# Reordering the phase A prologue (input statistics, first normalisations, mask gate) and pulling the first quantisation steps and the down scale earlier

A Trainium2 kernel in raw Bass, reviewed for correctness before it was run.

## The reference

~~~python
import numpy as np
import jax
import jax.numpy as jnp
def _softmax(x, axis=-1):
    return jax.nn.softmax(x, axis=axis)
def _gelu(x):
    return jax.nn.gelu(x, approximate=True)
def _silu(x):
    return jax.nn.silu(x)
def _sigmoid(x):
    return jax.nn.sigmoid(x)
def _layernorm(x, axis=-1, eps=1e-05):
    m = jnp.mean(x, axis=axis, keepdims=True)
    v = jnp.var(x, axis=axis, keepdims=True)
    return (x - m) / jnp.sqrt(v + eps)
def _scatter_add(tgt, idx, src, axis=0):
    return tgt.at[idx].add(src)
def _segment_sum(src, seg, n):
    return jax.ops.segment_sum(src, seg, n)
kernel_name = 'mk_flamingo_gated_d2_seqx_r8_effa5f'
def setup_inputs(seed: int=0):
    np.random.seed(seed)
    _w = jnp.asarray
    def _rec_inputs():
        import jax
        import jax.numpy as jnp
        _rk = jax.random.key(seed)
        x = -0.000125 + 0.9999 * jax.random.normal(jax.random.fold_in(_rk, 1), (8, 128, 256), jnp.float32)
        _lenS = 128 - jax.random.randint(jax.random.fold_in(_rk, 7), (8,), 0, max(1, 128 // 4) + 1, jnp.int32)
        _lenS2 = 128 - jax.random.randint(jax.random.fold_in(_rk, 8), (8,), 0, max(1, 128 // 4) + 1, jnp.int32)
        _ctx_2048P = jax.random.normal(jax.random.fold_in(_rk, 11), (8, 16, 256), jnp.float32)
        _ctx_2048c = jax.random.dirichlet(jax.random.fold_in(_rk, 511), 0.3 * jnp.ones((16,), jnp.float32), (8, 128))
        _ctx_2048t = jnp.einsum('bsk,bkd->bsd', _ctx_2048c, _ctx_2048P)
        _ctx_2048t = _ctx_2048t * jax.lax.rsqrt(jnp.mean(jnp.square(_ctx_2048t)) + 1e-12) * 0.953939
        ctx_2048 = -0.000514642 + 1.00011 * (_ctx_2048t + 0.3 * jax.random.normal(jax.random.fold_in(_rk, 611), (8, 128, 256), jnp.float32))
        _validS = jnp.arange(128)[None, :] < _lenS[:, None]
        _validS2 = jnp.arange(128)[None, :] < _lenS2[:, None]
        _causal = jnp.tril(jnp.ones((128, 128), dtype=bool))
        mask_BxS2_bk0 = jnp.logical_not(jnp.broadcast_to(_validS2[:, :], (8, 128)))
        mask_BxS2_ik0 = jnp.where(jnp.broadcast_to(_validS2[:, :], (8, 128)), 0, 1).astype(jnp.int32)
        _g = jax.random.normal(jax.random.fold_in(_rk, 9001), (2, 2), jnp.float32)
        _g = jnp.sign(_g) * jnp.maximum(jnp.abs(_g), 1.0) + (_g == 0) * 1.0
        g_xattn = _g[0]
        g_ffn = _g[1]
        return (x, ctx_2048, mask_BxS2_bk0, mask_BxS2_ik0, g_xattn, g_ffn)
    x, ctx_2048, mask_BxS2_bk0, mask_BxS2_ik0, g_xattn, g_ffn = _rec_inputs()
    def _L0_xattn_setup():
        import jax, jax.numpy as jnp
        import numpy as np
        key = jax.random.key(seed)
        k1, k2, k3 = jax.random.split(key, 3)
        B, S, D, M = (8, 256, 256, 128)
        hidden_states = jax.random.normal(k1, (B, S, D), dtype=jnp.float32)
        memory_tokens = jax.random.normal(k2, (B, M, D), dtype=jnp.float32)
        memory_mask = jax.random.randint(k3, (B, M), 0, 2).astype(jnp.bool_)
        return {'hidden_states': hidden_states, 'memory_tokens': memory_tokens, 'memory_mask': memory_mask}
    _L0_xattn_all = _L0_xattn_setup()
    _L0_xattn_in = {k: v for k, v in _L0_xattn_all.items() if k in ()}
    del _L0_xattn_all
    def _L0_ffn_setup():
        import jax, jax.numpy as jnp
        import numpy as np
        D_MODEL = 256
        D_FF = 1024
        GSIZE = 64
        ACT_BITS = 8
        QB = 2 ** (ACT_BITS - 1) - 1
        EPS = 1e-05
        def _ste(x, q):
            return x + jax.lax.stop_gradient(q - x)
        def _quant_weight_1b(w):
            scale = jnp.mean(jnp.abs(w))
            return _ste(w, jnp.sign(w) * scale)
        def _quant_act(x):
            shp = x.shape
            xg = x.reshape(shp[:-1] + (shp[-1] // GSIZE, GSIZE))
            s = jnp.clip(jnp.max(jnp.abs(xg), axis=-1, keepdims=True), EPS, None)
            q = jnp.round(jnp.clip(xg * (QB / s), -QB, QB)) * (s / QB)
            return _ste(x, q.reshape(shp))
        def _bitlinear(x, w):
            return _quant_act(x) @ _quant_weight_1b(w).T
        key = jax.random.key(seed)
        kx, k1, k2, k3 = jax.random.split(key, 4)
        x = jax.random.normal(kx, (4, 256, D_MODEL), dtype=jnp.float32)
        w1 = jax.random.normal(k1, (D_FF, D_MODEL), dtype=jnp.float32) * 0.02
        w2 = jax.random.normal(k2, (D_FF, D_MODEL), dtype=jnp.float32) * 0.02
        w3 = jax.random.normal(k3, (D_MODEL, D_FF), dtype=jnp.float32) * 0.02
        return {'x': x, 'w1': w1, 'w2': w2, 'w3': w3}
    _L0_ffn_all = _L0_ffn_setup()
    _L0_ffn_in = {k: v for k, v in _L0_ffn_all.items() if k in ('w1', 'w2', 'w3')}
    del _L0_ffn_all
    def _L1_xattn_setup():
        import jax, jax.numpy as jnp
        import numpy as np
        import math
        H = 256
        NH = 16
        HD = H // NH
        EPS_LN = 1e-05
        RES_SCALE_MAX = 0.3
        def _nan_clean(x, lim=10000.0):
            return jnp.nan_to_num(x, nan=0.0, posinf=lim, neginf=-lim)
        key = jax.random.key(seed)
        ks = jax.random.split(key, 12)
        B, S, T = (4, 256, 32)
        std = 1.0 / math.sqrt(H)
        return {'hidden_states': jax.random.normal(ks[0], (B, S, H), jnp.float32), 'audio_tokens': jax.random.normal(ks[1], (B, T, H), jnp.float32), 'attention_mask': jax.random.randint(ks[2], (B, T), 0, 2, jnp.int32), 'Wq': jax.random.normal(ks[3], (H, H), jnp.float32) * std, 'bq': jnp.zeros((H,), jnp.float32), 'Wk': jax.random.normal(ks[4], (H, H), jnp.float32) * std, 'bk': jnp.zeros((H,), jnp.float32), 'Wv': jax.random.normal(ks[5], (H, H), jnp.float32) * std, 'bv': jnp.zeros((H,), jnp.float32), 'Wo': jax.random.normal(ks[6], (H, H), jnp.float32) * std, 'bo': jnp.zeros((H,), jnp.float32), 'ln_gamma': jnp.ones((H,), jnp.float32), 'ln_beta': jnp.zeros((H,), jnp.float32), 'residual_scale': jnp.float32(0.05)}
    _L1_xattn_all = _L1_xattn_setup()
    _L1_xattn_in = {k: v for k, v in _L1_xattn_all.items() if k in ('Wq', 'bq', 'Wk', 'bk', 'Wv', 'bv', 'Wo', 'bo', 'ln_gamma', 'ln_beta', 'residual_scale')}
    del _L1_xattn_all
    def _L1_ffn_setup():
        import jax, jax.numpy as jnp
        import numpy as np
        DIM_IN = 256
        DIM_HIDDEN = 1024
        key = jax.random.key(seed)
        k_x, k_g, k_u, k_d = jax.random.split(key, 4)
        s_in = 1.0 / np.sqrt(DIM_IN)
        s_hid = 1.0 / np.sqrt(DIM_HIDDEN)
        x = jax.random.normal(k_x, (4, 256, DIM_IN), dtype=jnp.float32)
        w_gate = jax.random.uniform(k_g, (DIM_HIDDEN, DIM_IN), jnp.float32, -s_in, s_in)
        w_up = jax.random.uniform(k_u, (DIM_HIDDEN, DIM_IN), jnp.float32, -s_in, s_in)
        w_down = jax.random.uniform(k_d, (DIM_IN, DIM_HIDDEN), jnp.float32, -s_hid, s_hid)
        return {'x': x, 'w_gate': w_gate, 'w_up': w_up, 'w_down': w_down}
    _L1_ffn_all = _L1_ffn_setup()
    _L1_ffn_in = {k: v for k, v in _L1_ffn_all.items() if k in ('w_gate', 'w_up', 'w_down')}
    del _L1_ffn_all
    return {'x': x, 'ctx_2048': ctx_2048, 'mask_BxS2_bk0': mask_BxS2_bk0, 'mask_BxS2_ik0': mask_BxS2_ik0, 'g_xattn': g_xattn, 'g_ffn': g_ffn, 'L0_ffn_w1': _L0_ffn_in['w1'], 'L0_ffn_w2': _L0_ffn_in['w2'], 'L0_ffn_w3': _L0_ffn_in['w3'], 'L1_xattn_Wq': _L1_xattn_in['Wq'], 'L1_xattn_bq': _L1_xattn_in['bq'], 'L1_xattn_Wk': _L1_xattn_in['Wk'], 'L1_xattn_bk': _L1_xattn_in['bk'], 'L1_xattn_Wv': _L1_xattn_in['Wv'], 'L1_xattn_bv': _L1_xattn_in['bv'], 'L1_xattn_Wo': _L1_xattn_in['Wo'], 'L1_xattn_bo': _L1_xattn_in['bo'], 'L1_xattn_ln_gamma': _L1_xattn_in['ln_gamma'], 'L1_xattn_ln_beta': _L1_xattn_in['ln_beta'], 'L1_xattn_residual_scale': _L1_xattn_in['residual_scale'], 'L1_ffn_w_gate': _L1_ffn_in['w_gate'], 'L1_ffn_w_up': _L1_ffn_in['w_up'], 'L1_ffn_w_down': _L1_ffn_in['w_down']}
def reference(x, ctx_2048, mask_BxS2_bk0, mask_BxS2_ik0, g_xattn, g_ffn, L0_ffn_w1, L0_ffn_w2, L0_ffn_w3, L1_xattn_Wq, L1_xattn_bq, L1_xattn_Wk, L1_xattn_bk, L1_xattn_Wv, L1_xattn_bv, L1_xattn_Wo, L1_xattn_bo, L1_xattn_ln_gamma, L1_xattn_ln_beta, L1_xattn_residual_scale, L1_ffn_w_gate, L1_ffn_w_up, L1_ffn_w_down):
    import jax
    import jax.numpy as jnp
    def _L0_xattn_ref(hidden_states, memory_tokens, memory_mask):
        import jax, jax.numpy as jnp
        import numpy as np
        B, S, D = hidden_states.shape
        scale = 1.0 / jnp.sqrt(jnp.asarray(D, hidden_states.dtype))
        scores = jnp.einsum('bsd,bmd->bsm', hidden_states, memory_tokens) * scale
        neg_inf = jnp.asarray(-1e+30, scores.dtype)
        scores = jnp.where(memory_mask[:, None, :], scores, neg_inf)
        attn = jax.nn.softmax(scores, axis=-1)
        readout = jnp.einsum('bsm,bmd->bsd', attn, memory_tokens)
        valid_b = jnp.any(memory_mask, axis=-1)
        out = jnp.where(valid_b[:, None, None], readout, jnp.zeros_like(readout))
        return out
    def _L0_ffn_ref(x, w1, w2, w3):
        import jax, jax.numpy as jnp
        import numpy as np
        D_MODEL = 256
        D_FF = 1024
        GSIZE = 64
        ACT_BITS = 8
        QB = 2 ** (ACT_BITS - 1) - 1
        EPS = 1e-05
        def _ste(x, q):
            return x + jax.lax.stop_gradient(q - x)
        def _quant_weight_1b(w):
            scale = jnp.mean(jnp.abs(w))
            return _ste(w, jnp.sign(w) * scale)
        def _quant_act(x):
            shp = x.shape
            xg = x.reshape(shp[:-1] + (shp[-1] // GSIZE, GSIZE))
            s = jnp.clip(jnp.max(jnp.abs(xg), axis=-1, keepdims=True), EPS, None)
            q = jnp.round(jnp.clip(xg * (QB / s), -QB, QB)) * (s / QB)
            return _ste(x, q.reshape(shp))
        def _bitlinear(x, w):
            return _quant_act(x) @ _quant_weight_1b(w).T
        h = jax.nn.silu(_bitlinear(x, w1)) * _bitlinear(x, w2)
        return _bitlinear(h, w3)
    def _L1_xattn_ref(hidden_states, audio_tokens, attention_mask, Wq, bq, Wk, bk, Wv, bv, Wo, bo, ln_gamma, ln_beta, residual_scale):
        import jax, jax.numpy as jnp
        import numpy as np
        import math
        H = 256
        NH = 16
        HD = H // NH
        EPS_LN = 1e-05
        RES_SCALE_MAX = 0.3
        def _nan_clean(x, lim=10000.0):
            return jnp.nan_to_num(x, nan=0.0, posinf=lim, neginf=-lim)
        B, S, _ = hidden_states.shape
        T = audio_tokens.shape[1]
        hs = _nan_clean(hidden_states).astype(jnp.float32)
        at = _nan_clean(audio_tokens).astype(jnp.float32)
        def proj(x, W, b, L):
            y = x @ W.T + b
            return y.reshape(B, L, NH, HD).transpose(0, 2, 1, 3)
        q = _nan_clean(proj(hs, Wq, bq, S))
        k = _nan_clean(proj(at, Wk, bk, T))
        v = _nan_clean(proj(at, Wv, bv, T))
        scale = max(math.sqrt(HD), 1e-08)
        scores = jnp.einsum('bhsd,bhtd->bhst', q, k) / scale
        scores = jnp.clip(scores, -50.0, 50.0)
        scores = jnp.nan_to_num(scores, nan=0.0, posinf=50.0, neginf=-50.0)
        attend = (attention_mask.astype(jnp.float32) > 0.5)[:, None, None, :]
        scores = jnp.where(attend, scores, -10000.0)
        scores = jnp.clip(scores, -50.0, 50.0)
        probs = jax.nn.softmax(scores, axis=-1)
        probs = jnp.nan_to_num(probs, nan=0.0, posinf=1.0, neginf=0.0)
        probs = probs / (probs.sum(axis=-1, keepdims=True) + 1e-08)
        ctx = jnp.einsum('bhst,bhtd->bhsd', probs, v)
        ctx = ctx.transpose(0, 2, 1, 3).reshape(B, S, H)
        delta = _nan_clean(ctx @ Wo.T + bo)
        rs = jnp.clip(residual_scale, 0.0, RES_SCALE_MAX)
        delta = rs * delta
        mu = delta.mean(axis=-1, keepdims=True)
        var = jnp.mean((delta - mu) ** 2, axis=-1, keepdims=True)
        delta = (delta - mu) / jnp.sqrt(var + EPS_LN) * ln_gamma + ln_beta
        return delta
    def _L1_ffn_ref(x, w_gate, w_up, w_down):
        import jax, jax.numpy as jnp
        import numpy as np
        DIM_IN = 256
        DIM_HIDDEN = 1024
        gate = jnp.einsum('bsd,hd->bsh', x, w_gate)
        up = jnp.einsum('bsd,hd->bsh', x, w_up)
        gated = jax.nn.silu(gate) * up
        return jnp.einsum('bsh,dh->bsd', gated, w_down)
    x = x + jnp.tanh(g_xattn[0]) * _L0_xattn_ref(_layernorm(x, axis=-1), ctx_2048, mask_BxS2_bk0)
    x = x + jnp.tanh(g_ffn[0]) * _L0_ffn_ref(_layernorm(x, axis=-1), L0_ffn_w1, L0_ffn_w2, L0_ffn_w3)
    x = x + jnp.tanh(g_xattn[1]) * _L1_xattn_ref(_layernorm(x, axis=-1), ctx_2048, mask_BxS2_ik0, L1_xattn_Wq, L1_xattn_bq, L1_xattn_Wk, L1_xattn_bk, L1_xattn_Wv, L1_xattn_bv, L1_xattn_Wo, L1_xattn_bo, L1_xattn_ln_gamma, L1_xattn_ln_beta, L1_xattn_residual_scale)
    x = x + jnp.tanh(g_ffn[1]) * _L1_ffn_ref(_layernorm(x, axis=-1), L1_ffn_w_gate, L1_ffn_w_up, L1_ffn_w_down)
    return x
_drawn_inputs = setup_inputs
def setup_inputs(seed=0):
    import zlib
    import numpy as np
    out = dict(_drawn_inputs(seed))
    spreads = {'g_ffn': (-1.0, 0.6),
     'L1_xattn_bq': (0.0, 0.279),
     'L1_xattn_bk': (0.0, 0.8),
     'L1_xattn_bv': (0.0, 0.1),
     'L1_xattn_bo': (0.0, 0.1),
     'L1_xattn_ln_gamma': (1.0, 0.2),
     'L1_xattn_ln_beta': (0.0, 0.1)}
    factors = {'L0_ffn_w1': 5.587, 'L0_ffn_w2': 5.087, 'L0_ffn_w3': 5.126}
    for name, (base, spread) in spreads.items():
        noise = np.random.default_rng([zlib.crc32(name.encode()), seed]).standard_normal(out[name].shape)
        drawn = base * np.exp(spread * noise) if base else spread * noise
        out[name] = jnp.asarray(drawn.astype(out[name].dtype))
    for name, factor in factors.items():
        out[name] = (out[name] * factor).astype(out[name].dtype)
    return out
~~~

## The kernel before

This version passed the check below.

Parts that the change does not touch are left out, as marked.

~~~python
import math
from contextlib import ExitStack
import concourse.bass as bass
from concourse import mybir
P = 128
NT = 8
D = 256
DC = D // P
FF = 1024
FC = FF // P
HALF = FF // 2
GS = 64
NH = 16
HD = D // NH
HB32 = 32
CT4 = P // HB32
HPC = P // HD
TG = 512
NG = NT * P // TG
TPG = TG // P
QB = 127.0
Q_EPS = 1e-5
LN_EPS = 1e-5
NEG = 1e30
MAGIC = 1.5 * 2.0 ** 23
CLIP = 50.0
EXP_HI = math.exp(CLIP)
EXP_LO = math.exp(-CLIP)
RES_MAX = 0.3
WARMUPS = 14
KV_PARTS = (("k", 0), ("v", 0), ("k", 1), ("k", 2), ("v", 1), ("k", 3), ("v", 2), ("v", 3))
KV_AT = (1, 2, 2, 3, 4, 5, 6, 7)
SIGN_ORDER = (0, 2, 4, 6, 1, 3, 5, 7)
SIGN_AT = {3: (0, 1, 2), 4: (3, 4), 5: (5, 6), 6: (7, 8), 7: (9, 10, 11)}
ABS_AT = {3: (0, 1), 4: (2, 3), 5: (4,), 6: (5, 6), 7: (7,)}
# ... lines 36 to 39 left out
ALU = mybir.AluOpType
ACT = mybir.ActivationFunctionType
AX = mybir.AxisListType
# ... lines 43 to 50 left out
def gated_block(nc, x, ctx, ctx_t, mask_b, mask_i, scalars, w0_in, w3_0, wqkvo, bq, bk, bv, bo,
                gamma, beta, w1_in, wd_1, ident_in, heads_in, out):
    with ExitStack() as stack:
        def sb(name, shape, dt=F32):
            return stack.enter_context(nc.sbuf_tensor(name, shape, dt))
        def sem(name):
            return stack.enter_context(nc.semaphore(name))
        X = sb("X", [P, NT, D])
        CTX = sb("CTX", [P, NT, D])
        CTXT = sb("CTXT", [P, DC, NT * P])
        MASK8 = sb("MASK8", [P, NT, P], U8)
        KTA = sb("KTA", [P, NT, DC, P])
        MASKI = sb("MASKI", [P, NT], I32)
        SC_HI = sb("SC_HI", [P, NT])
        GATES = sb("GATES", [P, 5])
        TANHG = sb("TANHG", [P, 4])
        VG = sb("VG", [P, NT])
        ident = sb("ident", [P, P])
        HM = sb("HM", [P, HPC])
        ONES = sb("ONES", [P, P])
        WARM = sb("WARM", [P, 1])
        MHALF = sb("MHALF", [P, 1])
        WRAW = sb("WRAW", [P, 3, DC * FF])
        SGN = sb("SGN", [P, 3, DC * FF], F32R)
        ABSP = sb("ABSP", [P, NT + 4])
        ABSS = sb("ABSS", [P, 3])
        WSC = sb("WSC", [P, 3])
        WHI = sb("WHI", [P, 3, DC * FF], F32R)
        WLO = sb("WLO", [P, 3, DC * FF], F32R)
        WQK = sb("WQK", [P, 4, DC, D])
        BQ = sb("BQ", [P, DC])
        BK = sb("BK", [P, DC])
        BV = sb("BV", [P, D])
        BO = sb("BO", [P, D])
        GAM = sb("GAM", [P, D])
        BET = sb("BET", [P, D])
        RES = sb("RES", [P, 1])
        ST = sb("ST", [P, 2, 6])
        STA = sb("STA", [P, NT, 6])
        MVS = sb("MVS", [P, NT, 2])
        RSTD = sb("RSTD", [P, NT])
# ... lines 92 to 97 left out
        XH = sb("XH", [P, 2, D])
        HT = sb("HT", [P, 2, DC, P])
        QM = sb("QM", [P, 2, DC, 2, P])
        AB = QM[:].rearrange("p b c e n -> p (b c e) n")
        SM = AB[:, 0:2, :]
        NMX = sb("NMX", [P, 2])
        EX = AB[:, 2:4, :]
        SUM = sb("SUM", [P, 2])
        RC = sb("RC", [P, 1])
        RR = sb("RR", [P, 1])
        ET = AB[:, 4:6, :]
        NMB = sb("NMB", [P, NT])
        NEG1 = sb("NEG1", [P, 1])
        C127 = sb("C127", [P, 1])
        XN = sb("XN", [P, 2, D // GS, GS + 1])
        XSD = sb("XSD", [P, 2, 4])
        XR = sb("XR", [P, 4])
        XRS = sb("XRS", [P, 4])
        XV = sb("XV", [P, D // GS + 1, GS + 1])
        XW = sb("XW", [P, D + GS])
        XQ = sb("XQ", [P, 2, D])
        XQH = sb("XQH", [P, 2, DC, P], F32R)
        XQL = sb("XQL", [P, 2, DC, P], F32R)
        SIL = sb("SIL", [P, 2, HALF])
        HBQ = sb("HBQ", [P, 4, FF])
        HB = sb("HB", [P, 2, FF // GS, GS + 1])
        MASKB = HBQ[:, 0, :].rearrange("p (t n) -> p t n", t=NT)
        HSD = sb("HSD", [P, 2, FF // GS])
        HR = sb("HR", [P, 2, FF // GS])
        HQ = HBQ[:, 2:4, :]
        HQH = sb("HQH", [P, FC, P], F32R)
        HQL = sb("HQL", [P, FC, P], F32R)
        V1 = sb("V1", [P, 2, NH, HB32])
        SEL = sb("SEL", [P, 2 * CT4, HB32])
        SPREAD = sb("SPREAD", [P, 2 * DC, P])
        VA = CTX
        PAR = sb("PAR", [P, 2])
        BQM = sb("BQM", [P, DC, 2])
        PR = HBQ[:].rearrange("p (b a) n -> p b (a n)", b=2)
        RD = sb("RD", [P, P // 2])
        C_OUT = HB[:].rearrange("p b g s -> p (b g s)")[:, 0:6 * D].rearrange("p (k n) -> p k n",
                                                                              k=6)
        OT, DL, XD, PV, D1, D2 = (C_OUT[:, k, :] for k in range(6))
        HTH = SGN[:, 0, :].rearrange("p (c n) -> p c n", c=DC)
        HTL = SGN[:, 1, :].rearrange("p (c n) -> p c n", c=DC)
        GUH = SGN[:, 2, 0:2 * TG].rearrange("p (b n) -> p b n", b=2)
        GUL = SGN[:, 2, 2 * TG:4 * TG].rearrange("p (b n) -> p b n", b=2)
        SG = SIL
        GU = QM[:].rearrange("p b c e n -> p b (c e n)")
        PB = [stack.enter_context(nc.psum_tensor(f"PB{i}", [P, 512], F32)) for i in range(8)]
# ... lines 148 to 166 left out
        def head_at(h):
            c, j, e = h // HPC, h % HPC // 2, h % 2
            return j * 4 * P + (2 * c + e) * P
        ld = {n: sem("ld_" + n) for n in ("x", "x2", "ctxt", "ctxt2", "ctx", "ctx2", "mask", "small",
                                          "ident", "w0", "w0b", "w3", "qk", "kv", "bk", "bias",
                                          "w1", "wd")}
        set_act, set_dve, set_pool = sem("set_act"), sem("set_dve"), sem("set_pool")
        set_pad = sem("set_pad")
        set_a = sem("set_a")
# ... lines 176 to 243 left out
                sp.dma_start(o[i], X[:, 2 * i:2 * i + 2, :]).then_inc(stored, 16)
            sp.wait_ge(stored, 16 * NT // 2)
        @block.gpsimd
        def _(pool):
            nc.gpsimd.memset(MHALF[:], -0.5).then_inc(set_pool, 1)
            nc.gpsimd.memset(ONES[:], 1.0).then_inc(set_pool, 1)
            nc.gpsimd.memset(NEG1[:], -1.0).then_inc(set_pad, 1)
            nc.gpsimd.memset(C127[:], QB).then_inc(set_pad, 1)
            nc.gpsimd.memset(XN[:, :, :, GS:], Q_EPS).then_inc(set_pad, 1)
            nc.gpsimd.memset(HB[:, :, :, GS:], Q_EPS).then_inc(set_pad, 1)
            nc.gpsimd.memset(XV[:, D // GS:, :], 0.0).then_inc(set_pad, 1)
            nc.gpsimd.memset(V1[:], 0.0).then_inc(set_pool, 1)
            nc.gpsimd.memset(SEL[:], 0.0).then_inc(set_pool, 1)
            pool.wait_ge(set_pool, 4)
            for r in range(2 * CT4):
                nc.gpsimd.memset(SEL[:, r, r:r + 1], 1.0).then_inc(set_pool, 1)
            nc.gpsimd.memset(SEL[:, 0, 2 * CT4:], 1.0).then_inc(set_pool, 1)
            def rstd(t, m):
                pool.wait_ge(ve_ready, m + 3)
                nc.gpsimd.tensor_tensor(RSTD[:, bass.ds(t, 1)], MVS[:, bass.ds(t, 1), 1],
                                        MHALF[:], ALU.pow).then_inc(rstd_ready, 1)
            pool.wait_ge(set_pool, 1)
            for half in range(2):
                ts = slice(half * NT // 2, (half + 1) * NT // 2)
                pool.wait_ge(ve_ready, half + 1)
                nc.gpsimd.tensor_tensor(RSTD[:, ts], MVS[:, ts, 1],
                                        MHALF[:].broadcast_to([P, NT // 2]), ALU.pow
                                        ).then_inc(rstd_ready, 1)
            def norm_a(t, p):
                pool.wait_ge(xt_done, t - 1)
                pool.wait_ge(rstd_ready, 1 if t < NT // 2 else 2)
                nc.gpsimd.tensor_scalar(XH[:, p, :], X[:, t, :], MVS[:, t, 0:1],
                                        RSTD[:, t:t + 1], ALU.subtract, ALU.mult
                                        ).then_inc(ln_done, 1)
            def x_offset(t):
                nc.gpsimd.tensor_tensor(NMB[:, t:t + 1], MVS[:, t, 0:1], NEG1[:], ALU.mult
                                        ).then_inc(nm_x, 1)
                pool.wait_ge(nm_x, 2 * t + 1)
                pool.wait_ge(rstd_ready, t + 3)
                nc.gpsimd.tensor_tensor(NMB[:, t:t + 1], NMB[:, t:t + 1], RSTD[:, t:t + 1],
                                        ALU.mult).then_inc(nm_x, 1)
            def spread_rows(c, half):
                at = 4 * c + half
                rows = ident[:].rearrange("p (j s) -> p j s", s=HB32)[:, :, at:at + 3:2]
                nc.gpsimd.tensor_copy(
                    SPREAD[:, 2 * c + half, :].rearrange("p (j e d) -> p j e d", e=2, d=HD),
                    rows.unsqueeze(3).broadcast_to([P, CT4, 2, HD])).then_inc(set_spread, 1)
            x_groups = [P, D // GS, GS]
            def x_view(buf):
                return buf.rearrange("p (g s) -> p g s", s=GS)
            def x_factor(t):
                pool.wait_ge(b_xd, 5 * t + 2)
                nc.gpsimd.tensor_tensor(XRS[:], XR[:], C127[:].broadcast_to([P, D // GS]),
                                        ALU.mult).then_inc(b_xd, 1)
            def x_scale(t, p):
                x_factor(t)
                pool.wait_ge(b_xd, 5 * t + 3)
                nc.gpsimd.tensor_tensor(XV[:, 0:D // GS, 0:GS], XN[:, p, :, 0:GS],
                                        XRS[:].unsqueeze(2).broadcast_to(x_groups), ALU.mult
                                        ).then_inc(b_xd, 1)
            def x_quantised(t, p):
                pool.wait_ge(b_xd, 5 * t + 5)
                pool.wait_ge(xt_done, NT + t - 1)
                nc.gpsimd.tensor_tensor(x_view(XQ[:, p, :]), x_view(XW[:, 0:D]),
                                        XSD[:, p, :].unsqueeze(2).broadcast_to(x_groups),
                                        ALU.mult).then_inc(b_xq, 1)
            def step_a(t, p):
                if live(t + 2):
                    norm_a(t + 2, p)
                if live(t - 2):
                    rstd(t - 2, t - 2)
                    x_offset(t - 2)
                if t == 6:
                    x_scale(0, 0)
                if t == 7:
                    x_quantised(0, 0)
                    x_scale(1, 1)
            pool.wait_ge(set_pad, 5)
            for t in range(NT + 2):
                step_a(t, t % 2)
            x_quantised(1, 1)
            pool.wait_ge(ld["ident"], 16)
            for c in range(DC):
                for half in range(2):
                    spread_rows(c, half)
            def halves(buf, p, half):
                return buf[:, p, half * HALF:(half + 1) * HALF].rearrange("p (g s) -> p g s",
                                                                          s=GS)
            def spread(buf, p, half):
                g = HALF // GS
                return buf[:, p, half * g:(half + 1) * g].unsqueeze(2).broadcast_to([P, g, GS])
            def scale_h(t, p, half):
                pool.wait_ge(b_r, 2 * t + half + 1)
                h = h_part(p, half)
                nc.gpsimd.tensor_tensor(h, h, spread(HR, p, half), ALU.mult).then_inc(b_v, 1)
            def quantised_h(t, p, half):
                need(pool, b_ht, 2 * t - 3 + half)
                pool.wait_ge(b_w, 4 * t + 2 * half + 2)
                nc.gpsimd.tensor_tensor(halves(HQ, p, half), h_part(p, half),
                                        spread(HSD, p, half), ALU.mult).then_inc(b_hq, 1)
            def w_lo_slice(j):
                pool.wait_ge(w_hi, 2 * j + 2)
                for part in up_down(j):
                    nc.gpsimd.tensor_tensor(part(WLO), part(WRAW), part(WHI).bitcast(F32),
                                            ALU.subtract).then_inc(w_lo, 1)
            def step_b(t, p):
                if live(t - 1):
                    scale_h(t - 1, 1 - p, 1)
                if live(t + 2):
                    x_scale(t + 2, p)
                if live(t - 3):
                    rstd(t - 3, t - 3 + NT)
# ... lines 356 to 358 left out
                if live(t + 2):
                    x_quantised(t + 2, p)
                quantised_h(t, p, 0)
            pipeline(step_b, lag=0)
            def v_tile(t, p):
                for e in range(2):
                    need(pool, c_pv, t - 1)
                    nc.gpsimd.tensor_tensor(
# ... lines 367 to 370 left out
                        BV[:].rearrange("p (g e d) -> p g e d", e=2, d=HD)[:, :, e, :],
                        ALU.add).then_inc(c_v, 1)
            def step_c(t, p):
                if live(t - 2):
# ... lines 375 to 384 left out
                if live(t - 2):
# ... lines 386 to 388 left out
                    pool.wait_ge(c_xb, t - 1)
                    nc.gpsimd.tensor_tensor(X[:, t - 2, :], X[:, t - 2, :], D2, ALU.add
                                            ).then_inc(x_done, 1)
                if live(t):
                    pool.wait_ge(ln_done, t + 1 + NT)
                    nc.gpsimd.tensor_tensor(X[:, t, :], X[:, t, :], BET[:], ALU.add
                                            ).then_inc(c_xb, 1)
            scale_h(NT - 1, 1, 1)
# ... lines 397 to 413 left out
        def _(dve):
            def stats_sum(t, p, m):
                dve.wait_ge(x_done, m + 1)
                nc.vector.bn_stats(ST[:, p, :], X[:, t, :]).then_inc(st_done, 1)
            def stats_mean(t, p, m):
                dve.wait_ge(st_done, m + 1)
                nc.vector.bn_aggr(MVS[:, t, :], ST[:, p, :]).then_inc(mv_ready, 1)
            def stats_eps(t, m):
                dve.wait_ge(mv_ready, m + 1)
                nc.vector.tensor_scalar(MVS[:, t, 1:2], MVS[:, t, 1:2], LN_EPS, None, ALU.add
                                        ).then_inc(ve_ready, 1)
            def stats(t, p, m):
                stats_sum(t, p, m)
                stats_mean(t, p, m)
                stats_eps(t, m)
            def norm(t, p, stage):
                n = t + stage * NT
                need(dve, xt_done, n - 1)
                if stage == 0:
                    dve.wait_ge(rstd_ready, 1)
                else:
                    dve.wait_ge(rstd_ready, n - NT + 3)
                nc.vector.tensor_scalar(XH[:, p, :], X[:, t, :], MVS[:, bass.ds(t, 1), 0],
                                        RSTD[:, bass.ds(t, 1)], ALU.subtract, ALU.mult
                                        ).then_inc(ln_done, 1)
            for half in range(2):
                ts = range(half * NT // 2, (half + 1) * NT // 2)
                dve.wait_ge(ld[("x", "x2")[half]], 16)
                for t in ts:
                    nc.vector.bn_stats(STA[:, t, :], X[:, t, :]).then_inc(st_in, 1)
                for t in ts:
                    dve.wait_ge(st_in, t + 1)
                    nc.vector.bn_aggr(MVS[:, t, :], STA[:, t, :]).then_inc(mv_in, 1)
                dve.wait_ge(mv_in, ts[-1] + 1)
                th = slice(ts[0], ts[-1] + 1)
                nc.vector.tensor_scalar(MVS[:, th, 1], MVS[:, th, 1], LN_EPS, None, ALU.add
                                        ).then_inc(ve_ready, 1)
                if half == 0:
                    norm(0, 0, 0)
                    norm(1, 1, 0)
                    dve.wait_ge(ld["mask"], 16)
                    nc.vector.tensor_scalar(MASKB, MASK8[:], -1.0, NEG, ALU.add, ALU.mult
                                            ).then_inc(set_dve, 1)
            def valid_gate():
                dve.wait_ge(set_dve, 1)
                nc.vector.tensor_reduce(VG[:], MASKB, AX.X, ALU.max).then_inc(set_dve, 1)
                dve.wait_ge(set_dve, 2)
                dve.wait_ge(set_act, 1)
                nc.vector.tensor_scalar(VG[:], VG[:], -0.5, TANHG[:, 0:1], ALU.is_gt, ALU.mult
                                        ).then_inc(set_a, 1)
            def step_a(t, p):
                if live(t):
                    dve.wait_ge(a_sc, t + 1)
                    need(dve, a_ex, t - 1)
                    nc.vector.scalar_tensor_tensor(
                        out=SM[:, p, :], in0=PB[2 + p][:, 0:P], scalar=1.0 / math.sqrt(D),
                        in1=MASKB[:, t, :], op0=ALU.mult, op1=ALU.add).then_inc(a_mk, 1)
                if live(t - 1):
                    dve.wait_ge(a_ex, t)
                    nc.vector.reciprocal(RC[:], SUM[:, 1 - p:2 - p]).then_inc(a_rc, 1)
                if live(t - 1):
                    dve.wait_ge(a_rc, 2 * t - 1)
                    if t == 1:
                        dve.wait_ge(set_a, 1)
                    nc.vector.tensor_scalar(RR[:], RC[:], VG[:, t - 1:t], None, ALU.mult
                                            ).then_inc(a_rc, 1)
                if live(t):
                    dve.wait_ge(a_mk, t + 1)
                    nc.vector.tensor_reduce(NMX[:, p:p + 1], SM[:, p, :], AX.X, ALU.max,
                                            negate=True).then_inc(a_mx, 1)
                if live(t - 1):
                    dve.wait_ge(a_rc, 2 * t)
                    dve.wait_ge(a_ro, t)
                    nc.vector.scalar_tensor_tensor(
                        out=X[:, t - 1, :], in0=PB[7 - p][:, 0:D], scalar=RR[:],
                        in1=X[:, t - 1, :], op0=ALU.mult, op1=ALU.add).then_inc(x_done, 1)
                if live(t - 2):
                    stats_mean(t - 2, p, t - 2)
                if live(t - 1):
                    stats_sum(t - 1, 1 - p, t - 1)
                if live(t - 2):
                    stats_eps(t - 2, t - 2)
                if t == 0:
                    valid_gate()
                if t - 1 in KV_AT:
                    for n in range(len(KV_PARTS)):
                        if KV_AT[n] == t - 1 and KV_PARTS[n][0] == "v":
                            v_out(n)
                if t == 3:
                    dve.wait_ge(ld["w0"], 16)
                if t == 5:
                    dve.wait_ge(ld["w0b"], 16)
                for k in ABS_AT.get(t, ()):
                    nc.vector.tensor_reduce(ABSP[:, k:k + 1], flat(WRAW)[:, k * 512:(k + 1) * 512],
                                            AX.X, ALU.add, apply_absolute_value=True
                                            ).then_inc(w_abs1, 1)
                if t in (6, 7):
                    x_round(t - 6)
                if t in (5, 6):
                    x_absmax(t - 5, t - 5)
                    x_recip(t - 5)
                if t == NT:
                    lo_x(0, 0)
            dve.wait_ge(set_dve, 1)
            def v_out(n):
                i = KV_PARTS[n][1]
                dve.wait_ge(c_kv, n + 1)
                nc.vector.tensor_copy(VA[:, 2 * i:2 * i + 2, :],
                                      PB[5][:].rearrange("p (t n) -> p t n", t=2)
                                      ).then_inc(c_vo, 1)
            def x_absmax(t, p):
                dve.wait_ge(xn_done, t + 1)
                need(dve, b_xq, t - 1)
                nc.vector.tensor_reduce(XSD[:, p, :], XN[:, p, :, :], AX.X, ALU.max,
                                        apply_absolute_value=True).then_inc(b_xd, 1)
            def x_recip(t):
                dve.wait_ge(b_xd, 5 * t + 1)
                nc.vector.reciprocal(XR[:], XSD[:, t % 2, :]).then_inc(b_xd, 1)
            def x_round(t):
                dve.wait_ge(b_xd, 5 * t + 4)
                need(dve, b_xq, t)
                nc.vector.tensor_scalar(XW[:], XV[:, :, 0:GS], MAGIC, -MAGIC, ALU.add, ALU.add
                                        ).then_inc(b_xd, 1)
            def lo_x(t, p):
                dve.wait_ge(b_xh, t + 1)
                nc.vector.tensor_tensor(XQL[:, p, :, :].rearrange("p c n -> p (c n)"),
# ... lines 540 to 555 left out
            def h_absmax(t, p, half):
                dve.wait_ge(b_h, 2 * t + half + 1)
                nc.vector.tensor_reduce(HSD[:, p, h_groups(half)], HB[:, p, h_groups(half), :],
                                        AX.X, ALU.max, apply_absolute_value=True
                                        ).then_inc(b_am, 1)
            def h_recip(t, p, half):
                dve.wait_ge(b_am, 2 * t + half + 1)
                nc.vector.reciprocal(HR[:, p, h_groups(half)], HSD[:, p, h_groups(half)]
                                     ).then_inc(b_r, 1)
            def update_b(u, p):
                dve.wait_ge(b_y, 2 * u + 2)
                nc.vector.scalar_tensor_tensor(
                    out=X[:, u, :], in0=PB[7][:, 0:D], scalar=WSC[:, 2:3], in1=X[:, u, :],
                    op0=ALU.mult, op1=ALU.add).then_inc(x_done, 1)
            def lo_h(u, k):
                dve.wait_ge(b_hh, 2 * u + k + 1)
                js = slice(4 * k, 4 * k + 4)
                nc.vector.tensor_tensor(HQL[:, js, :].rearrange("p c n -> p (c n)"), PB[5 + k][:],
                                        HQH[:, js, :].rearrange("p c n -> p (c n)").bitcast(F32),
                                        ALU.subtract).then_inc(b_hl, 1)
            def down_scale():
                dve.wait_ge(wsum3, 2)
                nc.vector.tensor_scalar(WSC[:, 2:3], PB[7][:, D:D + 1], 1.0 / (D * FF * QB),
                                        TANHG[:, 2:3], ALU.mult, ALU.mult).then_inc(wsc3, 1)
            def step_b(t, p):
                u = t + 2
                if live(u):
                    x_absmax(u, p)
                    x_recip(u)
                h_product(t, p, 0)
                h_absmax(t, p, 0)
                h_recip(t, p, 0)
                if live(t - 1):
                    lo_h(t - 1, 0)
                if live(t - 2):
                    update_b(t - 2, p)
                if live(t + 1):
                    lo_x(t + 1, 1 - p)
                if live(u):
                    x_round(u)
                if live(t - 2):
                    stats_sum(t - 2, p, t - 2 + NT)
                h_product(t, p, 1)
                if live(t - 2):
                    stats_mean(t - 2, p, t - 2 + NT)
                h_absmax(t, p, 1)
                if live(t - 2):
                    stats_eps(t - 2, t - 2 + NT)
                h_recip(t, p, 1)
                if live(t - 1):
                    lo_h(t - 1, 1)
                if t == 0:
                    dve.wait_ge(w_abs, 4)
                    nc.vector.tensor_reduce(ABSS[:, 2:3], ABSP[:, NT:NT + 4], AX.X, ALU.add
                                            ).then_inc(wsum3, 1)
                if t == 1:
                    down_scale()
                prepare_c(t)
            def prepare_c(t):
                if t == 3:
                    dve.wait_ge(ld["bias"], 16 * 7)
                    nc.vector.tensor_reduce(PAR[:], HM[:].rearrange("p (j e) -> p e j", e=2), AX.X,
                                            ALU.add).then_inc(set_q, 1)
                    nc.vector.tensor_scalar(SC_HI[:], MASKI[:], 0.5, None, ALU.is_gt
                                            ).then_inc(set_dve, 1)
                    nc.vector.tensor_scalar(RES[:], GATES[:, 4:5], 0.0, RES_MAX, ALU.max, ALU.min
                                            ).then_inc(set_dve, 1)
                if t == 4:
                    dve.wait_ge(set_q, 1)
                    nc.vector.tensor_tensor(BQM[:], BQ[:].unsqueeze(2).broadcast_to([P, DC, 2]),
                                            PAR[:].unsqueeze(1).broadcast_to([P, DC, 2]), ALU.mult
                                            ).then_inc(set_q, 1)
                    dve.wait_ge(set_dve, 4)
                    nc.vector.tensor_scalar(SC_HI[:], SC_HI[:], EXP_HI, EXP_LO, ALU.mult, ALU.max
                                            ).then_inc(set_dve, 1)
                    nc.vector.tensor_scalar(BO[:], BO[:], RES[:], None, ALU.mult
                                            ).then_inc(set_dve, 1)
                if t == 5:
                    nc.vector.tensor_scalar(GAM[:], GAM[:], TANHG[:, 1:2], None, ALU.mult
                                            ).then_inc(set_dve, 1)
                    nc.vector.tensor_scalar(BET[:], BET[:], TANHG[:, 1:2], None, ALU.mult
                                            ).then_inc(set_c, 1)
                if t >= 6:
                    norm(t - 6, t - 6, 2)
            dve.wait_ge(w_abs1, NT)
            nc.vector.tensor_reduce(ABSS[:, 0:2], ABSP[:, 0:NT].rearrange("p (m k) -> p m k", m=2),
                                    AX.X, ALU.add).then_inc(wsum, 1)
            dve.wait_ge(wsum, 2)
            nc.vector.tensor_scalar(WSC[:, 0:2], PB[5][:, 0:2], 1.0 / (D * FF * QB), None, ALU.mult
                                    ).then_inc(wsc, 1)
            dve.wait_ge(wsc, 1)
            pipeline(step_b, lag=0)
            dve.wait_ge(set_dve, 7)
            lo_h(NT - 1, 0)
            update_b(NT - 2, 0)
# ... lines 651 to 678 left out
            def step_c(t, p):
# ... lines 680 to 684 left out
                if live(t + 2):
                    norm(t + 2, p, 2)
                if live(t - 3):
                    norm_d(t - 3)
# ... lines 689 to 695 left out
                if live(t):
                    dve.wait_ge(c_ex, 4 * t + 4)
                    nc.vector.tensor_scalar(PR[:, p, :], PR[:, p, :], SC_HI[:, bass.ds(t, 1)],
                                            EXP_LO, ALU.min, ALU.max).then_inc(c_p, 1)
                if live(t - 3):
                    lo_d(t - 3)
# ... lines 702 to 704 left out
                if live(t - 1):
                    dve.wait_ge(c_dl, t)
                    need(dve, c_d1, t - 1)
                    nc.vector.scalar_tensor_tensor(
                        out=DL, in0=PB[5][:, 0:D], scalar=RES[:], in1=BO[:],
                        op0=ALU.mult, op1=ALU.add).then_inc(c_de, 1)
                    dve.wait_ge(c_de, t)
                    nc.vector.bn_stats(ST2[:], DL).then_inc(c_st, 1)
# ... lines 713 to 716 left out
                    nc.vector.tensor_scalar(NM2[:], MV2[:, 0:1], -1.0, None, ALU.mult
                                            ).then_inc(c_nm, 1)
                    nc.vector.tensor_scalar(VE2[:], MV2[:, 1:2], LN_EPS, None, ALU.add
                                            ).then_inc(c_ve, 1)
                if t == NT:
# ... lines 722 to 726 left out
            def update_d(g):
                for k in range(TPG):
# ... lines 729 to 733 left out
                    nc.vector.scalar_tensor_tensor(
                        out=X[:, t, :], in0=down_bank(g, k), scalar=TANHG[:, 3:4],
                        in1=X[:, t, :], op0=ALU.mult, op1=ALU.add).then_inc(x_done, 1)
            for n in range(2, NG * FC):
                gu_d(n)
# ... lines 739 to 743 left out
                if n == 2:
                    stats(NT - 1, 1, 3 * NT - 1)
                if n >= FC and n % FC == 1:
                    update_d(n // FC - 1)
            update_d(NG - 1)
        @block.scalar
        def _(act):
            act.dma_start(GATES[:], scalars.partition_broadcast(P)).then_inc(ld["small"], 16)
            act.dma_start(MASK8[:], mask_b.partition_broadcast(P)).then_inc(ld["mask"], 16)
            act.dma_start(ident[:], ident_in).then_inc(ld["ident"], 16)
            act.wait_ge(ld["small"], 16)
# ... lines 755 to 775 left out
            def k_out(n):
# ... lines 777 to 781 left out
                nc.scalar.activation(KTA[:, 4 * g:4 * g + 4, hc, :],
                                     PB[4][:].rearrange("p (t n) -> p t n", t=4),
                                     ACT.Identity, bias=BK[:, hc:hc + 1]).then_inc(c_ko, 1)
            def norm_x(t, p):
                act.wait_ge(nm_x, 2 * t + 2)
                need(act, b_xd, 5 * (t - 2) + 4)
# ... lines 788 to 791 left out
            def step_a(t, p):
                if live(t):
                    act.wait_ge(a_mx, t + 1)
                    need(act, a_te, t - 1)
                    need(act, a_rc, 2 * t - 2)
                    nc.scalar.activation(EX[:, p, :], SM[:, p, :], ACT.Exp,
                                         bias=NMX[:, p:p + 1], accum_out=SUM[:, p:p + 1]
                                         ).then_inc(a_ex, 1)
                    act.wait_ge(a_te, t + 1)
                    need(act, a_ro, t - 1)
                    nc.scalar.copy(ET[:, p, :], PB[2 + p][:, P:2 * P]).then_inc(a_et, 1)
                if live(t + 2):
                    copy_ht(t + 2, p, p, xt_done, a_sc, a_ht)
                if t - 1 in KV_AT:
                    for n in range(len(KV_PARTS)):
                        if KV_AT[n] == t - 1 and KV_PARTS[n][0] == "k":
                            k_out(n)
                if t == 3:
                    act.wait_ge(ld["w0"], 16)
                    act.wait_ge(ld["w0b"], 16)
                if t == 6:
                    act.wait_ge(ld["w3"], 16)
                if 4 <= t <= 6:
                    norm_x(t - 4, t % 2)
                for k in SIGN_AT.get(t, ()):
                    sign_slice(k)
            def hi_x(t, p):
                act.wait_ge(xt_done, t + NT + 1)
                need(act, b_gu, 2 * (t - 1))
                nc.scalar.copy(XQH[:, p, :, :].rearrange("p c n -> p (c n)"), PB[4][:, 0:D]
                               ).then_inc(b_xh, 1)
            copy_ht(0, 0, 0, xt_done, a_sc, a_ht)
            copy_ht(1, 1, 1, xt_done, a_sc, a_ht)
            act.wait_ge(set_pad, 5)
            for t in range(NT):
                step_a(t, t % 2)
            hi_x(0, 0)
            def hi_slice(j):
                if j == 0:
                    act.wait_ge(ld["w1"], 16)
                    act.wait_ge(ld["wd"], 16)
                for part in up_down(j):
                    nc.scalar.copy(part(WHI), part(WRAW)).then_inc(w_hi, 1)
            def q_out(t):
                act.wait_ge(set_q, 2)
                act.wait_ge(c_q, t + 1)
# ... lines 838 to 860 left out
            def step_b(t, p):
# ... lines 862 to 879 left out
                if live(t + 3):
                    norm_x(t + 3, 1 - p)
                if 2 <= t <= 6:
                    hi_slice(t - 2)
# ... lines 884 to 955 left out
        def _(pe):
# ... lines 957 to 1037 left out
            def gate_up(t, p, half):
# ... lines 1039 to 1042 left out
                for m in range(2):
                    for c in range(DC):
                        for k, part in enumerate((XQH, XQL)):
                            mm = nc.tensor.matmul(
                                PB[2 * half + m][:], part[:, p, c, :], sgn(m, c, a, b),
                                start=(c == 0 and k == 0), stop=(c == DC - 1 and k == 1))
                mm.then_inc(b_gu, 1)
            def down_b(u, k):
                if u == 0 and k == 0:
                    pe.wait_ge(w_sgn, NT + 4)
                    pe.wait_ge(wsc3, 1)
# ... lines 1054 to 1056 left out
                for j in range(4 * k, 4 * k + 4):
                    for i, part in enumerate((HQH, HQL)):
                        mm = nc.tensor.matmul(PB[7][:, 0:D], part[:, j, :], sgn3(j),
                                              start=(j == 0 and i == 0),
                                              stop=(j == FC - 1 and i == 1))
                mm.then_inc(b_y, 1)
            def transpose_hq(u, p, k):
# ... lines 1064 to 1205 left out
            def gate_up_d(n):
# ... lines 1207 to 1214 left out
                for m in range(2):
                    terms = ((HTH, WHI), (HTL, WHI), (HTH, WLO))
                    for c in range(DC):
                        for i, (act_part, w_part) in enumerate(terms):
                            mm = nc.tensor.matmul(
                                PB[2 * b + m][:], wcol(w_part, m, c, j),
                                act_part[:, c, g * TG:(g + 1) * TG],
                                start=(c == 0 and i == 0), stop=(c == DC - 1 and i == 2))
                mm.then_inc(d_gu, 1)
            def down_d(n):
# ... lines 1225 to 1229 left out
                for k in range(TPG):
                    ts = slice(k * P, (k + 1) * P)
                    terms = ((GUH, WHI), (GUH, WLO), (GUL, WHI))
                    for i, (act_part, w_part) in enumerate(terms):
                        mm = nc.tensor.matmul(
                            down_bank(g, k), act_part[:, b, ts], wdown(w_part, j),
                            start=(j == 0 and i == 0 and k % 2 == 0),
                            stop=(j == FC - 1 and i == 2), skip_group_check=True)
                    if j == FC - 1 and k == 1:
                        mm.then_inc(d_sum, 1)
                mm.then_inc(d_dn, 1)
# ... lines 1241 to 1248 left out
def kernel(**inputs):
# ... lines 1250 to 1254 left out
    args = [nc.dram_tensor(n, a.shape, mybir.dt.from_np(a.dtype), kind="ExternalInput").ap()
            for n, a in arrays.items()]
    out = nc.dram_tensor("out_dram", (NT, P, D), F32, kind="ExternalOutput").ap()
# ... lines 1258 to 1290 left out
~~~

## The change

The change shortens the start of the kernel. Pool normalises tiles 2 and 3 as soon as the first half of the statistics is ready, and DVE moves the second half of the statistics behind the first score tile. The activation quantisation of tiles 0 and 1 for the next phase starts one step earlier on ACT, DVE and Pool. The down-projection weight scale is computed right after the first gate product of step 1, so that the first down matmul can start sooner.

~~~diff
--- before.py
+++ after.py
@@ -262,9 +262,9 @@
                 pool.wait_ge(ve_ready, m + 3)
                 nc.gpsimd.tensor_tensor(RSTD[:, bass.ds(t, 1)], MVS[:, bass.ds(t, 1), 1],
                                         MHALF[:], ALU.pow).then_inc(rstd_ready, 1)
             pool.wait_ge(set_pool, 1)
-            for half in range(2):
+            def half_rstd(half):
                 ts = slice(half * NT // 2, (half + 1) * NT // 2)
                 pool.wait_ge(ve_ready, half + 1)
                 nc.gpsimd.tensor_tensor(RSTD[:, ts], MVS[:, ts, 1],
                                         MHALF[:].broadcast_to([P, NT // 2]), ALU.pow
@@ -307,22 +307,24 @@
                 nc.gpsimd.tensor_tensor(x_view(XQ[:, p, :]), x_view(XW[:, 0:D]),
                                         XSD[:, p, :].unsqueeze(2).broadcast_to(x_groups),
                                         ALU.mult).then_inc(b_xq, 1)
             def step_a(t, p):
-                if live(t + 2):
+                if t in (6, 7):
+                    x_quantised(t - 6, t - 6)
+                if t in (5, 6):
+                    x_scale(t - 5, t - 5)
+                if t >= 2 and live(t + 2):
                     norm_a(t + 2, p)
                 if live(t - 2):
                     rstd(t - 2, t - 2)
                     x_offset(t - 2)
-                if t == 6:
-                    x_scale(0, 0)
-                if t == 7:
-                    x_quantised(0, 0)
-                    x_scale(1, 1)
+            half_rstd(0)
+            norm_a(2, 0)
+            norm_a(3, 1)
+            half_rstd(1)
             pool.wait_ge(set_pad, 5)
             for t in range(NT + 2):
                 step_a(t, t % 2)
-            x_quantised(1, 1)
             pool.wait_ge(ld["ident"], 16)
             for c in range(DC):
                 for half in range(2):
                     spread_rows(c, half)
@@ -435,9 +437,9 @@
                     dve.wait_ge(rstd_ready, n - NT + 3)
                 nc.vector.tensor_scalar(XH[:, p, :], X[:, t, :], MVS[:, bass.ds(t, 1), 0],
                                         RSTD[:, bass.ds(t, 1)], ALU.subtract, ALU.mult
                                         ).then_inc(ln_done, 1)
-            for half in range(2):
+            def stats_half(half):
                 ts = range(half * NT // 2, (half + 1) * NT // 2)
                 dve.wait_ge(ld[("x", "x2")[half]], 16)
                 for t in ts:
                     nc.vector.bn_stats(STA[:, t, :], X[:, t, :]).then_inc(st_in, 1)
@@ -447,21 +449,21 @@
                 dve.wait_ge(mv_in, ts[-1] + 1)
                 th = slice(ts[0], ts[-1] + 1)
                 nc.vector.tensor_scalar(MVS[:, th, 1], MVS[:, th, 1], LN_EPS, None, ALU.add
                                         ).then_inc(ve_ready, 1)
-                if half == 0:
-                    norm(0, 0, 0)
-                    norm(1, 1, 0)
-                    dve.wait_ge(ld["mask"], 16)
-                    nc.vector.tensor_scalar(MASKB, MASK8[:], -1.0, NEG, ALU.add, ALU.mult
-                                            ).then_inc(set_dve, 1)
-            def valid_gate():
-                dve.wait_ge(set_dve, 1)
-                nc.vector.tensor_reduce(VG[:], MASKB, AX.X, ALU.max).then_inc(set_dve, 1)
+            def gate_rows():
                 dve.wait_ge(set_dve, 2)
                 dve.wait_ge(set_act, 1)
                 nc.vector.tensor_scalar(VG[:], VG[:], -0.5, TANHG[:, 0:1], ALU.is_gt, ALU.mult
                                         ).then_inc(set_a, 1)
+            stats_half(0)
+            dve.wait_ge(ld["mask"], 16)
+            nc.vector.tensor_scalar(MASKB, MASK8[:], -1.0, NEG, ALU.add, ALU.mult
+                                    ).then_inc(set_dve, 1)
+            norm(0, 0, 0)
+            norm(1, 1, 0)
+            dve.wait_ge(set_dve, 1)
+            nc.vector.tensor_reduce(VG[:], MASKB, AX.X, ALU.max).then_inc(set_dve, 1)
             def step_a(t, p):
                 if live(t):
                     dve.wait_ge(a_sc, t + 1)
                     need(dve, a_ex, t - 1)
@@ -493,9 +495,10 @@
                     stats_sum(t - 1, 1 - p, t - 1)
                 if live(t - 2):
                     stats_eps(t - 2, t - 2)
                 if t == 0:
-                    valid_gate()
+                    stats_half(1)
+                    gate_rows()
                 if t - 1 in KV_AT:
                     for n in range(len(KV_PARTS)):
                         if KV_AT[n] == t - 1 and KV_PARTS[n][0] == "v":
                             v_out(n)
@@ -506,16 +509,15 @@
                 for k in ABS_AT.get(t, ()):
                     nc.vector.tensor_reduce(ABSP[:, k:k + 1], flat(WRAW)[:, k * 512:(k + 1) * 512],
                                             AX.X, ALU.add, apply_absolute_value=True
                                             ).then_inc(w_abs1, 1)
-                if t in (6, 7):
-                    x_round(t - 6)
                 if t in (5, 6):
-                    x_absmax(t - 5, t - 5)
-                    x_recip(t - 5)
+                    x_round(t - 5)
+                if t in (4, 5):
+                    x_absmax(t - 4, t - 4)
+                    x_recip(t - 4)
                 if t == NT:
                     lo_x(0, 0)
-            dve.wait_ge(set_dve, 1)
             def v_out(n):
                 i = KV_PARTS[n][1]
                 dve.wait_ge(c_kv, n + 1)
                 nc.vector.tensor_copy(VA[:, 2 * i:2 * i + 2, :],
@@ -582,8 +584,10 @@
                 if live(u):
                     x_absmax(u, p)
                     x_recip(u)
                 h_product(t, p, 0)
+                if t == 1:
+                    down_scale()
                 h_absmax(t, p, 0)
                 h_recip(t, p, 0)
                 if live(t - 1):
                     lo_h(t - 1, 0)
@@ -607,10 +611,8 @@
                 if t == 0:
                     dve.wait_ge(w_abs, 4)
                     nc.vector.tensor_reduce(ABSS[:, 2:3], ABSP[:, NT:NT + 4], AX.X, ALU.add
                                             ).then_inc(wsum3, 1)
-                if t == 1:
-                    down_scale()
                 prepare_c(t)
             def prepare_c(t):
                 if t == 3:
                     dve.wait_ge(ld["bias"], 16 * 7)
@@ -810,10 +812,10 @@
                     act.wait_ge(ld["w0"], 16)
                     act.wait_ge(ld["w0b"], 16)
                 if t == 6:
                     act.wait_ge(ld["w3"], 16)
-                if 4 <= t <= 6:
-                    norm_x(t - 4, t % 2)
+                if 3 <= t <= 5:
+                    norm_x(t - 3, (t - 3) % 2)
                 for k in SIGN_AT.get(t, ()):
                     sign_slice(k)
             def hi_x(t, p):
                 act.wait_ge(xt_done, t + NT + 1)
~~~

## The check

The check is the build for the chip, then a run in the instruction-level simulator with its race detector on. The run must end, and the outputs must be finite and agree with the reference within bounds. The ways it can end:

A. it passes
B. a data race: two accesses to the same memory (SBUF, PSUM or DRAM) that nothing orders, a PSUM bank conflict among them
C. a semaphore race: a wait that different increments can meet, or an increment or clear that is not ordered with a wait and can change what the wait sees
D. deadlock or hang: instructions wait on each other for ever, whether the build finds the cycle, the simulator stops, or the run times out
E. NaN or inf turns up in an output or on the way
F. wrong values: finite, but they differ from the reference by more than the check allows
G. a read of memory that was never written or still holds another tile's data, or an access out of bounds
H. the build refuses the kernel: no space, an operand or instruction that the hardware rules do not allow, or a check of the builder such as low-precision accumulation
I. the chip stops the program with an error

## The review, before the run

Some PE and SP code is not shown. PE is taken to wait `ln_done >= t+1` before transposing tile t, which matches `pool.wait_ge(ln_done, t + 1 + NT)` in phase C.

**`b_xd` chain.** Each tile takes five increments: absmax 5t+1, recip 5t+2, factor 5t+3, scale 5t+4, round 5t+5.
- DVE now runs absmax and recip of tile 0 at t=4. At t=5 it runs round(0), then absmax(1) and recip(1). Round(1) follows at t=6.
- Pool runs `x_scale(0)` at t=5, `x_quantised(0)` then `x_scale(1)` at t=6, and `x_quantised(1)` at t=7.
- The values stay in strict order, because round(0) precedes absmax(1) on DVE and `x_factor(1)` waits for 7.
- XV, XW, XR and XSD are each reused behind these waits. Round(1) also needs `b_xq >= 1`, which Pool gives before `x_scale(1)`. Safe.

**`norm_x` one step earlier.**
- Tiles 0, 1, 2 use buffers 0, 1, 0, as before.
- `norm_x(0)` at ACT t=3 needs `nm_x >= 2` from Pool t=2, which needs `ve_ready >= 3` from DVE t=2.
- `norm_x(2)` at ACT t=5 needs `b_xd >= 4` from the start of Pool t=5, which needs DVE t=4. No cycle.
- `norm_a(7)` now sits behind `x_scale(0)`. That adds only the tail of DVE t=4, whose new need is `xn_done >= 1` from ACT t=3.

**`ve_ready`, `rstd_ready`, MVS, RSTD.**
- `ve_ready` still counts half 0, half 1, then `stats_eps(0)` as 3. `rstd_ready` counts likewise.
- `norm_a(4)` needs `rstd_ready >= 2`, and `half_rstd(1)` precedes it.
- DVE's `stats_half(1)` writes MVS entries 4 to 7 while Pool reads entries 2 and 3. The bytes are disjoint.
- `stats_half(1)` waits for `a_sc >= 1`, which needs nothing from `half_rstd(1)`.

**`set_dve`, MASKB, VG.** The mask increments to 1 and the VG reduce to 2. The moved `dve.wait_ge(set_dve, 1)` still precedes every MASKB read. Later counts up to 7 are unchanged.

**`down_scale`.** It now waits `wsum3 >= 2` before `h_absmax(1, 1, 0)` and `h_recip`. This hangs only if PE issues the sum matmul behind work that needs something DVE issues after this wait. That PE order is not visible, so a small risk stays.

**`ln_done`, the least trusted place.** Two engines increment it at the start: DVE in `norm(0)` and `norm(1)`, then Pool from `norm_a(2)` on. PE's wait for 2, before it transposes tile 1, is meant to be met by `norm(1)`.

Before the change, Pool ran both halves of the rstd loop first. The second trip had `pool.wait_ge(ve_ready, half + 1)` with value 2. DVE made that second increment after `norm(0)` and `norm(1)` in program order, so `norm_a(2)` was ordered after `norm(1)`.

Now `norm_a(2, 0)` stands between `half_rstd(0)` and `half_rstd(1)`. Its waits are:
- `pool.wait_ge(xt_done, t - 1)` with value 1, which follows only the transpose of tile 0 and hence only `norm(0)`;
- `rstd_ready >= 1`, which Pool raised itself after `ve_ready >= 1`. DVE made that increment before either norm.

Nothing orders `norm_a(2)` after `norm(1)`. If `norm(1)` is slow, `ln_done` goes 1 from `norm(0)`, then 2 from `norm_a(2)`. PE's wait for 2 passes while XH[:, 1] is unwritten or half written.

In likely timing `norm(1)` runs right behind `norm(0)` and wins easily, so values would come out right. A detector that judges by ordering still sees two unordered increments that can each meet one wait. `norm_a(3)` adds nothing new, because it waits `xt_done >= 2` and follows `norm_a(2)` on Pool.

Shapes, dtypes and arithmetic are untouched, so numerics and build rules carry little risk.

Chances: A 0.13, B 0.06, C 0.72, D 0.05, E 0.01, F 0.01, G 0.01, H 0.01, I 0.00.

Forecast: C

## The result

The version failed with a semaphore race.

~~~text
SemaphoreRace: Pool (I-113) increments semaphore 133:ln_done from 2 to 3 and is not ordered after PE (I-1988)'s wait for it >= 2, which can be met by DVE (I-514) (incremented it to 2) and also by this update: on hardware the wait may pass after either.
~~~

## The repair

A later version passed the same check. Against the failing version:

~~~diff
--- before.py
+++ after.py
@@ -265,18 +265,19 @@
             pool.wait_ge(set_pool, 1)
             def half_rstd(half):
                 ts = slice(half * NT // 2, (half + 1) * NT // 2)
                 pool.wait_ge(ve_ready, half + 1)
                 nc.gpsimd.tensor_tensor(RSTD[:, ts], MVS[:, ts, 1],
                                         MHALF[:].broadcast_to([P, NT // 2]), ALU.pow
                                         ).then_inc(rstd_ready, 1)
             def norm_a(t, p):
                 pool.wait_ge(xt_done, t - 1)
+                pool.wait_ge(ln_done, t)
                 pool.wait_ge(rstd_ready, 1 if t < NT // 2 else 2)
                 nc.gpsimd.tensor_scalar(XH[:, p, :], X[:, t, :], MVS[:, t, 0:1],
                                         RSTD[:, t:t + 1], ALU.subtract, ALU.mult
                                         ).then_inc(ln_done, 1)
             def x_offset(t):
                 nc.gpsimd.tensor_tensor(NMB[:, t:t + 1], MVS[:, t, 0:1], NEG1[:], ALU.mult
                                         ).then_inc(nm_x, 1)
                 pool.wait_ge(nm_x, 2 * t + 1)
                 pool.wait_ge(rstd_ready, t + 3)
~~~

## Why

**What the message names.** At the start, `ln_done` is raised first by two DVE calls, `norm(0, 0, 0)` and `norm(1, 1, 0)`. After them every phase A increment comes from Pool's `norm_a`, beginning with tile 2. DVE I-514 "incremented it to 2", so it is `norm(1, 1, 0)`. Pool I-113 takes it from 2 to 3, so it is Pool's first increment, `norm_a(2, 0)`. PE I-1988 waits for 2. PE's code is left out, but the second count stands for tile 1 in `XH[:, 1]`.

**The order before the change.** Pool ran both trips of `for half in range(2):` before any `norm_a`. The second trip held `pool.wait_ge(ve_ready, half + 1)` with value 2. DVE made its second `ve_ready` increment in its own second trip. The calls `norm(0, 0, 0)` and `norm(1, 1, 0)` sat in the first trip, behind its own `ve_ready` increment. `norm_a(2)` therefore came after `norm(1)`, through a wait that served another purpose.

**The order after the change.** Pool runs `half_rstd(0)`, `norm_a(2, 0)`, `norm_a(3, 1)`, `half_rstd(1)`. `norm_a(2, 0)` itself has two waits:
- `pool.wait_ge(xt_done, t - 1)` with value 1 follows the transpose of tile 0, and so only `norm(0)`.
- `pool.wait_ge(rstd_ready, 1 if t < NT // 2 else 2)` with value 1 is met by Pool's own `half_rstd(0)`. That needs `ve_ready >= 1`, which `stats_half(0)` raises before either norm.

Once `norm(0)` has made the count 1, either `norm(1)` or `norm_a(2)` can make it 2, and PE's wait passes on either. In this run DVE came first and Pool second, so the checker objected to the missing order and not to a wrong value.

`norm_a(3)` is not a second case. Its `xt_done >= 2` follows the transpose of tile 1, which stands behind PE's wait.

**The repair.** One line is added to `norm_a`: `pool.wait_ge(ln_done, t)`. For t = 2 it needs the count to be 2. Pool has added nothing by then, so only the two DVE norms can supply it. The tile 2 increment now follows `norm(1)`, and the value 2 always means that tiles 0 and 1 are written.

This is a cure and not a silencer, since it restores the producer order that the count stands for. It does not order Pool after PE's wait, and it need not: an increment that always comes after `norm(1)` can no longer stand in for it.

For t = 3 to 7 the earlier increments are the two from DVE and t − 2 from Pool itself. The wait can always be met there and adds no dependence on another engine.

**What has nothing to do with it.** The repaired version differs by this line alone and passes. The earlier `x_scale`, `x_quantised`, `x_round`, `x_absmax` and `norm_x`, the moved `down_scale`, the mask work placed before the norms and the late `stats_half(1)` all stay. The change needed was only for the new place of `norm_a(2, 0)`.

**Not settled.** PE's line for I-1988 is not printed. That it guards the transpose of tile 1 is drawn from the count and from `xt_done`.

## On a chip

By the code, harm is possible: if `norm_a(2)` finished before `norm(1)`, PE could read `XH[:, 1]` before tile 1 was fully written, giving silently wrong values for that tile. The window is narrow, because `norm_a(2)` must first wait for the transpose of tile 0 while `norm(1)` comes right behind `norm(0)` on DVE. In the simulated run DVE came first; no chip run is shown.

## The review in hindsight

The review named the fault and the letter. The deciding step was to ask what each remaining wait of `norm_a(2, 0)` stands for: "Nothing orders `norm_a(2)` after `norm(1)`." It reached this by comparing the old Pool order, where the second trip's `ve_ready` wait of 2 came first, with the new order, where `half_rstd(1)` stands behind both `norm_a` calls.

It also foresaw that DVE would win in likely timing and that the objection would be to order alone. The message bears this out, with Pool going "from 2 to 3".

Its dismissal of `norm_a(3)` through `xt_done >= 2` holds. The leftover doubt about `down_scale` came from PE lines that are left out. The repaired version keeps that move and passes, so it caused no hang in that check.

## What to carry to other kernels

When two engines increment one counting semaphore, a wait for n is sound only if no increment beyond the n it stands for can arrive before all of those n have; the order among those n does not matter to it. When a block is moved ahead of a wait, list every order that wait supplied, including those it supplied by accident to a semaphore it never names. Having the later producer wait for the count its predecessors must have reached, as `pool.wait_ge(ln_done, t)` does, states that order directly and no longer leans on a wait placed for something else. Check the count again if the producers are reordered.
